# TensorE warm-up matmuls ahead of the first adjacency pieces in a two-layer graph kernel

A Trainium2 kernel in raw Bass, reviewed for correctness before it was run.

## The reference

~~~python
import numpy as np
import jax
import jax.numpy as jnp
def _softmax(x, axis=-1):
    return jax.nn.softmax(x, axis=axis)
def _gelu(x):
    return jax.nn.gelu(x, approximate=True)
def _silu(x):
    return jax.nn.silu(x)
def _sigmoid(x):
    return jax.nn.sigmoid(x)
def _layernorm(x, axis=-1, eps=1e-05):
    m = jnp.mean(x, axis=axis, keepdims=True)
    v = jnp.var(x, axis=axis, keepdims=True)
    return (x - m) / jnp.sqrt(v + eps)
def _scatter_add(tgt, idx, src, axis=0):
    return tgt.at[idx].add(src)
def _segment_sum(src, seg, n):
    return jax.ops.segment_sum(src, seg, n)
kernel_name = 'mk_adj_resnorm_d2_adj_r2_572398'
def setup_inputs(seed: int=0):
    np.random.seed(seed)
    _w = jnp.asarray
    def _rec_inputs():
        import jax
        import jax.numpy as jnp
        _gk = jax.random.key(seed)
        x = -0.0002928 + 1 * jax.random.normal(jax.random.fold_in(_gk, 1), (4096, 256), jnp.float32)
        _a = jax.random.bernoulli(jax.random.fold_in(_gk, 2), 0.000488281, (4096, 4096))
        _a = jnp.logical_or(_a, jnp.eye(4096, dtype=bool))
        _af = _a.astype(jnp.float32)
        _af = _af * jax.random.uniform(jax.random.fold_in(_gk, 3), (4096, 4096), jnp.float32, 0.05, 1)
        adj = _af
        return (x, adj)
    x, adj = _rec_inputs()
    def _L0_gnn_setup():
        import jax, jax.numpy as jnp
        import numpy as np
        N = 4096
        IN_F = 256
        OUT_F = 256
        key = jax.random.key(seed)
        k1, k2, k3, k4 = jax.random.split(key, 4)
        input = jax.random.normal(k1, (N, IN_F), dtype=jnp.float32)
        adj = jax.random.uniform(k2, (N, N), dtype=jnp.float32)
        W = jax.random.normal(k3, (OUT_F, IN_F), dtype=jnp.float32) / np.sqrt(IN_F)
        b = jax.random.normal(k4, (OUT_F,), dtype=jnp.float32) * 0.01
        return {'input': input, 'adj': adj, 'W': W, 'b': b}
    _L0_gnn_all = _L0_gnn_setup()
    _L0_gnn_in = {k: v for k, v in _L0_gnn_all.items() if k in ('W', 'b')}
    del _L0_gnn_all
    def _L1_gnn_setup():
        import jax, jax.numpy as jnp
        import numpy as np
        EPS = 1e-08
        key = jax.random.key(seed)
        k1, k2, k3, k4 = jax.random.split(key, 4)
        N, IN, OUT = (4096, 256, 256)
        x = jax.random.normal(k1, (N, IN), dtype=jnp.float32)
        adj = jax.random.uniform(k2, (N, N), dtype=jnp.float32)
        W = jax.random.normal(k3, (OUT, IN), dtype=jnp.float32) * (1.0 / np.sqrt(IN))
        b = jax.random.normal(k4, (OUT,), dtype=jnp.float32) * 0.01
        return {'x': x, 'adj': adj, 'W': W, 'b': b}
    _L1_gnn_all = _L1_gnn_setup()
    _L1_gnn_in = {k: v for k, v in _L1_gnn_all.items() if k in ('W', 'b')}
    del _L1_gnn_all
    return {'x': x, 'adj': adj, 'L0_gnn_W': _L0_gnn_in['W'], 'L0_gnn_b': _L0_gnn_in['b'], 'L1_gnn_W': _L1_gnn_in['W'], 'L1_gnn_b': _L1_gnn_in['b']}
def reference(x, adj, L0_gnn_W, L0_gnn_b, L1_gnn_W, L1_gnn_b):
    import jax
    import jax.numpy as jnp
    def _L0_gnn_ref(input, adj, W, b):
        import jax, jax.numpy as jnp
        import numpy as np
        N = 4096
        IN_F = 256
        OUT_F = 256
        h = jnp.einsum('ni,oi->no', input, W) + b
        return adj @ h
    def _L1_gnn_ref(x, adj, W, b):
        import jax, jax.numpy as jnp
        import numpy as np
        EPS = 1e-08
        deg = adj.sum(axis=1)
        dis = (deg + EPS) ** (-0.5)
        a_norm = dis[:, None] * adj * dis[None, :]
        h = a_norm @ x
        return h @ W.T + b
    x = _layernorm(x + _L0_gnn_ref(x, adj, L0_gnn_W, L0_gnn_b), axis=-1)
    x = _layernorm(x + _L1_gnn_ref(x, adj, L1_gnn_W, L1_gnn_b), axis=-1)
    return x
_drawn_inputs = setup_inputs
def setup_inputs(seed=0):
    import zlib
    import numpy as np
    out = dict(_drawn_inputs(seed))
    spreads = {}
    factors = {'L0_gnn_b': 6.01, 'L1_gnn_b': 8.0}
    for name, (base, spread) in spreads.items():
        noise = np.random.default_rng([zlib.crc32(name.encode()), seed]).standard_normal(out[name].shape)
        drawn = base * np.exp(spread * noise) if base else spread * noise
        out[name] = jnp.asarray(drawn.astype(out[name].dtype))
    for name, factor in factors.items():
        out[name] = (out[name] * factor).astype(out[name].dtype)
    return out
~~~

## The kernel before

This version passed the check below.

~~~python
from contextlib import ExitStack
import concourse.bass as bass
from concourse import mybir
F32 = mybir.dt.float32
F32R = mybir.dt.float32r
ALU = mybir.AluOpType
ACT = mybir.ActivationFunctionType
P = 128
N = 4096
F = 256
LAYERS = 2
FH = F // P
WIDE = 512
ROWS = N // WIDE
IB = WIDE // P
JB = 4
CH = N // P // JB
RAW = 4
SPLIT = 2
LN_EPS = 1e-5
DEG_EPS = 1e-8
EARLY = 2
assert EARLY == SPLIT and CH % RAW == 0 and CH % SPLIT == 0 and IB == JB
def same(g, n):
    return isinstance(g, int) and g == n
def graph_layers(nc, x, adj_t, w_t, biases, out):
    x_v = x.rearrange("(k j p) f -> k p j f", p=P, j=JB)
    out_v = out.rearrange("(r b p) f -> r p b f", p=P, b=IB)
    with ExitStack() as ctx:
        def sb(name, shape, dt=F32):
            return ctx.enter_context(nc.sbuf_tensor(name, shape, dt))
        def psum(name, shape):
            return ctx.enter_context(nc.psum_tensor(name, shape, F32))
        def sem(name):
            return ctx.enter_context(nc.semaphore(name))
        rows = sb("rows", [P, N // P, F])
        feat_hi = sb("feat_hi", [P, N // P, F], F32R)
        feat_lo = sb("feat_lo", [P, N // P, F], F32R)
        raw = sb("raw", [P, RAW, JB * WIDE])
        adj_hi = sb("adj_hi", [P, SPLIT, JB * WIDE], F32R)
        adj_lo = sb("adj_lo", [P, SPLIT, JB * WIDE], F32R)
        deg_acc = sb("deg_acc", [P, JB * WIDE])
        deg_part = sb("deg_part", [P, WIDE])
        gath_hi = sb("gath_hi", [P, FH * WIDE], F32R)
        gath_lo = sb("gath_lo", [P, FH * WIDE], F32R)
        w_hi = sb("w_hi", [P, LAYERS, FH * F], F32R)
        w_lo = sb("w_lo", [P, LAYERS, FH * F], F32R)
        bias = sb("bias", [P, LAYERS, F])
        summed = sb("summed", [P, IB, F])
        done = sb("done", [P, IB, F])
        w_raw = done[:, :, :].rearrange("p (l h) o -> p l (h o)", l=LAYERS)
        ones = sb("ones", [P, 1])
        eps = sb("eps", [P, 2])
        stats = sb("stats", [P, IB, 6])
        mean_var = sb("mean_var", [P, IB, 2])
        root = sb("root", [P, 2, IB])
        rstd = sb("rstd", [P, IB])
        shift = sb("shift", [P, IB])
        dis = sb("dis", [P, N // P])
        gathered = psum("gathered", [P, 2, FH * WIDE])
        lin = psum("lin", [P, IB, F])
        deg = psum("deg", [P, IB])
        raw_loaded = [sem(f"raw_loaded{s}") for s in range(RAW)]
        x_loaded = [sem(f"x_loaded{k}") for k in range(EARLY, CH)]
        piece_loaded = [sem(f"piece_loaded{q}") for q in range(EARLY * JB)]
        w_loaded = sem("w_loaded")
        bias_loaded = sem("bias_loaded")
        out_stored = sem("out_stored")
        hi_ready = sem("hi_ready")
        lo_ready = sem("lo_ready")
        hi_used = sem("hi_used")
        chunk_used = sem("chunk_used")
        feat_hi_ready = sem("feat_hi_ready")
        feat_lo_ready = sem("feat_lo_ready")
        piece_hi_ready = sem("piece_hi_ready")
        piece_feat_lo_ready = sem("piece_feat_lo_ready")
        piece_lo_ready = sem("piece_lo_ready")
        w_hi_ready = sem("w_hi_ready")
        w_lo_ready = sem("w_lo_ready")
        constants_ready = sem("constants_ready")
        deg_added = sem("deg_added")
        deg_folded = sem("deg_folded")
        deg_part_ready = sem("deg_part_ready")
        deg_ready = sem("deg_ready")
        gath_hi_ready = sem("gath_hi_ready")
        gath_lo_ready = sem("gath_lo_ready")
        lin_ready = sem("lin_ready")
        lin_read = sem("lin_read")
        row_summed = sem("row_summed")
        row_stats = sem("row_stats")
        row_moments = sem("row_moments")
        root_ready = sem("root_ready")
        rstd_ready = sem("rstd_ready")
        shift_ready = sem("shift_ready")
        rows_done = sem("rows_done")
        half_summed = sem("half_summed")
        half_hi_ready = sem("half_hi_ready")
        residual_ready = sem("residual_ready")
        block_done = sem("block_done")
        last_lin = [lin[:, 0, :], lin[:, 2, :], gathered[:, 0, 0:F], gathered[:, 0, WIDE:WIDE + F]]
        def half(t, s, h, n):
            return t[:, s, h * n:(h + 1) * n]
        def piece_ready(engine, of_pieces, of_chunks, q):
            if q % JB < JB - 1:
                engine.wait_ge(of_pieces, q - q // JB + 1)
            else:
                engine.wait_ge(of_chunks, q // JB + 1)
        with nc.Block() as block:
            @block.sync
            def _(sp):
                def load_chunk(g, row, k):
                    sp.dma_start(raw[:, k % RAW, :].rearrange("p (j i) -> p j i", j=JB),
                                 adj_t[row, k]).then_inc(raw_loaded[k % RAW], 16)
                def load_row_layer0(g):
                    for k in range(CH):
                        before = k - RAW
                        if before >= 1:
                            sp.wait_ge(deg_added, (CH - 1) * g + before)
                        elif before == 0:
                            sp.wait_ge(deg_added, (CH - 1) * g + 1)
                        else:
                            sp.wait_ge(deg_added, (CH - 1) * (g - 1) + before + CH)
                        load_chunk(g, g, k)
                def load_row_layer1(g, store):
                    for k in range(CH):
                        sp.wait_ge(lo_ready, CH * g + k - RAW + 1)
                        load_chunk(g, g - ROWS, k)
                        if store and k == 1:
                            store_row(g - 2)
                def store_row(g):
                    sp.wait_ge(rows_done, g + 1)
                    sp.dma_start(out_v[g - ROWS], done[:, :, :]).then_inc(out_stored, 16)
                for q in range(EARLY * JB):
                    k, j = divmod(q, JB)
                    sp.dma_start(rows[:, q, :], x_v[k, :, j, :]).then_inc(piece_loaded[q], 16)
                    sp.dma_start(half(raw, k, j, WIDE), adj_t[0, k, :, j, :]).then_inc(piece_loaded[q], 16)
                for k in range(EARLY, CH):
                    sp.dma_start(rows[:, k * JB:(k + 1) * JB, :], x_v[k]).then_inc(x_loaded[k - EARLY], 16)
                    if k >= RAW:
                        sp.wait_ge(deg_added, max(k - RAW, 1))
                    load_chunk(0, 0, k)
                    if k == 5:
                        sp.dma_start(w_raw, w_t.rearrange("l p h o -> p l (h o)")).then_inc(w_loaded, 16)
                        sp.dma_start(bias[:, :, :], biases.partition_broadcast(P)).then_inc(bias_loaded, 16)
                with sp.Fori(1, ROWS) as g:
                    load_row_layer0(g)
                for k in range(CH):
                    if k < RAW:
                        sp.wait_ge(deg_added, (CH - 1) * (ROWS - 1) + k - RAW + CH)
                    else:
                        sp.wait_ge(lo_ready, CH * ROWS + k - RAW + 1)
                    load_chunk(ROWS, 0, k)
                load_row_layer1(ROWS + 1, store=False)
                with sp.Fori(ROWS + 2, 2 * ROWS) as g:
                    load_row_layer1(g, store=True)
                store_row(2 * ROWS - 2)
                for b in range(IB):
                    sp.wait_ge(block_done, b + 1)
                    sp.dma_start(out_v[ROWS - 1, :, b, :], done[:, b, :]).then_inc(out_stored, 16)
                sp.wait_ge(out_stored, 16 * (ROWS - 1 + IB))
            @block.scalar
            def _(act):
                def split_chunk(g, k):
                    act.wait_ge(raw_loaded[k % RAW], 16 * (CH // RAW * g + k // RAW + (k % RAW >= EARLY)))
                    if not (isinstance(g, int) and CH * g + k < SPLIT):
                        act.wait_ge(hi_used, CH * g + k - SPLIT + 1)
                        act.wait_ge(lo_ready, CH * g + k - SPLIT + 1)
                    nc.scalar.copy(adj_hi[:, k % SPLIT, :], raw[:, k % RAW, :]).then_inc(hi_ready, 1)
                def split_gathered(g):
                    act.wait_ge(chunk_used, CH * (g + 1))
                    if not same(g, 0):
                        act.wait_ge(lin_ready, IB * g)
                    nc.scalar.copy(gath_hi[:, :], gathered[:, g % 2, :]).then_inc(gath_hi_ready, 1)
                def normalise(g, row, layer):
                    act.wait_ge(shift_ready, g + 1)
                    if layer == 1 and not same(g, ROWS):
                        act.wait_ge(out_stored, 16 * (g - ROWS))
                    for b in range(IB):
                        into = rows[:, row * IB + b, :] if layer == 0 else done[:, b, :]
                        last = nc.scalar.activation(into, summed[:, b, :], ACT.Identity,
                                                    bias=shift[:, b:b + 1], scale=rstd[:, b:b + 1])
                    last.then_inc(rows_done, 1)
                def roots(g, layer):
                    act.wait_ge(row_moments, IB * (g + 1))
                    if layer == 0:
                        nc.scalar.activation(root[:, 1, :], deg[:, :], ACT.Sqrt, bias=eps[:, 1:2])
                    nc.scalar.activation(root[:, 0, :], mean_var[:, :, 1], ACT.Sqrt,
                                         bias=eps[:, 0:1]).then_inc(root_ready, 1)
                def row(g, layer):
                    for k in range(CH):
                        if k == 1:
                            split_gathered(g - 1)
                        if k == 5:
                            roots(g - 1, layer)
                        split_chunk(g, k)
                        if k == 5:
                            normalise(g - 1, g - 1 - layer * ROWS, layer)
                def split_w(layer):
                    nc.scalar.copy(w_hi[:, layer, :], w_raw[:, layer, :]).then_inc(w_hi_ready, 1)
                for q in range(EARLY * JB):
                    k, j = divmod(q, JB)
                    act.wait_ge(piece_loaded[q], 32)
                    feat = nc.scalar.copy(feat_hi[:, q, :], rows[:, q, :])
                    adjacency = nc.scalar.copy(half(adj_hi, k, j, WIDE), half(raw, k, j, WIDE))
                    if j < JB - 1:
                        adjacency.then_inc(piece_hi_ready, 1)
                    else:
                        feat.then_inc(feat_hi_ready, 1)
                        adjacency.then_inc(hi_ready, 1)
                for k in range(EARLY, CH):
                    act.wait_ge(x_loaded[k - EARLY], 16)
                    blocks = slice(k * JB, (k + 1) * JB)
                    nc.scalar.copy(feat_hi[:, blocks, :], rows[:, blocks, :]).then_inc(feat_hi_ready, 1)
                    split_chunk(0, k)
                    if k == 6:
                        act.wait_ge(w_loaded, 16)
                        split_w(0)
                act.wait_ge(constants_ready, 1)
                row(1, 0)
                with act.Fori(2, ROWS) as g:
                    row(g, 0)
                for k in range(CH):
                    if k == 1:
                        split_gathered(ROWS - 1)
                    act.wait_ge(rows_done, k + 1)
                    act.wait_ge(chunk_used, CH * (ROWS - 1) + k + 1)
                    for j in range(k * JB, (k + 1) * JB):
                        last = nc.scalar.activation(feat_hi[:, j, :], rows[:, j, :], ACT.Copy,
                                                    scale=dis[:, j:j + 1])
                    last.then_inc(feat_hi_ready, 1)
                    if k == 5:
                        roots(ROWS - 1, 0)
                    split_chunk(ROWS, k)
                    if k == 2:
                        split_w(1)
                    if k == 5:
                        normalise(ROWS - 1, ROWS - 1, 0)
                row(ROWS + 1, 1)
                with act.Fori(ROWS + 2, 2 * ROWS) as g:
                    row(g, 1)
                g = 2 * ROWS - 1
                act.wait_ge(lin_ready, IB * g)
                for h in range(FH):
                    act.wait_ge(half_summed, h + 1)
                    nc.scalar.copy(gath_hi[:, h * WIDE:(h + 1) * WIDE],
                                   half(gathered, g % 2, h, WIDE)).then_inc(half_hi_ready, 1)
                for b in range(IB + 1):
                    if b < IB:
                        act.wait_ge(row_moments, IB * g + b + 1)
                        nc.scalar.activation(root[:, 0, b:b + 1], mean_var[:, b, 1:2], ACT.Sqrt,
                                             bias=eps[:, 0:1]).then_inc(root_ready, 1)
                    if b == 0:
                        act.wait_ge(out_stored, 16 * (ROWS - 1))
                    else:
                        act.wait_ge(shift_ready, g + b)
                        nc.scalar.activation(done[:, b - 1, :], summed[:, b - 1, :], ACT.Identity,
                                             bias=shift[:, b - 1:b], scale=rstd[:, b - 1:b]
                                             ).then_inc(block_done, 1)
            @block.vector
            def _(dve):
                def split_chunk(g, k):
                    dve.wait_ge(hi_ready, CH * g + k + 1)
                    if not (isinstance(g, int) and CH * g + k < SPLIT):
                        dve.wait_ge(chunk_used, CH * g + k - SPLIT + 1)
                    nc.vector.tensor_tensor(adj_lo[:, k % SPLIT, :], raw[:, k % RAW, :],
                                            adj_hi[:, k % SPLIT, :].bitcast(F32),
                                            ALU.subtract).then_inc(lo_ready, 1)
                def add_degrees(g, k):
                    if k == 1:
                        if not same(g, 0):
                            dve.wait_ge(deg_part_ready, g)
                        nc.vector.tensor_tensor(deg_acc[:, :], raw[:, 0, :], raw[:, 1, :],
                                                ALU.add).then_inc(deg_added, 1)
                    elif k > 1:
                        dve.wait_ge(deg_added, (CH - 1) * g + k - 1)
                        nc.vector.tensor_tensor(deg_acc[:, :], deg_acc[:, :], raw[:, k % RAW, :],
                                                ALU.add).then_inc(deg_added, 1)
                def fold_degrees(g):
                    dve.wait_ge(deg_added, (CH - 1) * (g + 1))
                    nc.vector.tensor_tensor(deg_acc[:, 0:2 * WIDE], deg_acc[:, 0:2 * WIDE],
                                            deg_acc[:, 2 * WIDE:4 * WIDE], ALU.add).then_inc(deg_folded, 1)
                    dve.wait_ge(deg_folded, g + 1)
                    if not same(g, 0):
                        dve.wait_ge(deg_ready, g)
                    nc.vector.tensor_tensor(deg_part[:, :], deg_acc[:, 0:WIDE],
                                            deg_acc[:, WIDE:2 * WIDE], ALU.add).then_inc(deg_part_ready, 1)
                def split_gathered(g):
                    dve.wait_ge(gath_hi_ready, g + 1)
                    nc.vector.tensor_tensor(gath_lo[:, :], gathered[:, g % 2, :], gath_hi[:, :].bitcast(F32),
                                            ALU.subtract).then_inc(gath_lo_ready, 1)
                def sum_rows(g, row, layer, blocks):
                    if blocks[0] == 0 and not same(g, 0):
                        dve.wait_ge(rows_done, g)
                    if blocks[0] == 0 and layer == 0:
                        dve.wait_ge(deg_ready, g + 1)
                    for b in blocks:
                        dve.wait_ge(lin_ready, IB * g + b + 2 - b % 2)
                        if layer == 0:
                            nc.vector.scalar_tensor_tensor(
                                summed[:, b, :], bias[:, 0, :], deg[:, b:b + 1], lin[:, b, :],
                                ALU.mult, ALU.add).then_inc(lin_read, 1)
                        else:
                            nc.vector.scalar_tensor_tensor(
                                summed[:, b, :], lin[:, b, :], dis[:, bass.ds(row * IB + b, 1)],
                                rows[:, row * IB + b, :], ALU.mult, ALU.add).then_inc(lin_read, 1)
                    for b in blocks:
                        dve.wait_ge(lin_read, IB * g + b + 1)
                        other = rows[:, row * IB + b, :] if layer == 0 else bias[:, 1, :]
                        nc.vector.tensor_tensor(summed[:, b, :], summed[:, b, :], other,
                                                ALU.add).then_inc(row_summed, 1)
                    for b in blocks:
                        dve.wait_ge(row_summed, IB * g + b + 1)
                        nc.vector.bn_stats(stats[:, b, :], summed[:, b, :]).then_inc(row_stats, 1)
                def stats_written(g):
                    dve.wait_ge(row_stats, IB * (g + 1))
                def moments(g):
                    for b in range(IB):
                        nc.vector.bn_aggr(mean_var[:, b, :], stats[:, b, :]).then_inc(row_moments, 1)
                def scales(g, row, layer):
                    dve.wait_ge(root_ready, g + 1)
                    if layer == 0:
                        nc.vector.reciprocal(dis[:, bass.ds(row * IB, IB)], root[:, 1, :])
                    nc.vector.reciprocal(rstd[:, :], root[:, 0, :]).then_inc(rstd_ready, 1)
                    dve.wait_ge(rstd_ready, g + 1)
                    nc.vector.scalar_tensor_tensor(shift[:, :], mean_var[:, :, 0], -1.0, rstd[:, :],
                                                   ALU.mult, ALU.mult).then_inc(shift_ready, 1)
                def row(g, layer, features=False):
                    degrees = layer == 0
                    for k in range(CH):
                        if features:
                            split_features(k)
                        if k == 4:
                            stats_written(g - 1)
                        if k == 5:
                            scales(g - 1, g - 1 - layer * ROWS, layer)
                        split_chunk(g, k)
                        if k == 0:
                            if degrees:
                                add_degrees(g - 1, CH - 1)
                            split_gathered(g - 1)
                            if degrees:
                                fold_degrees(g - 1)
                        if k == 2:
                            sum_rows(g - 1, g - 1 - layer * ROWS, layer, range(0, IB // 2))
                        if k == 3:
                            sum_rows(g - 1, g - 1 - layer * ROWS, layer, range(IB // 2, IB))
                        if k == 4:
                            moments(g - 1)
                        if k > 0 and degrees and not features:
                            add_degrees(g, k - 1)
                def split_features(k):
                    dve.wait_ge(feat_hi_ready, CH + k + 1)
                    for j in range(k * JB, (k + 1) * JB):
                        last = nc.vector.scalar_tensor_tensor(
                            feat_lo[:, j, :], rows[:, j, :], dis[:, j:j + 1], feat_hi[:, j, :].bitcast(F32),
                            ALU.mult, ALU.subtract)
                    last.then_inc(feat_lo_ready, 1)
                nc.vector.memset(ones[:, :], 1.0)
                nc.vector.memset(eps[:, 0:1], LN_EPS)
                nc.vector.memset(eps[:, 1:2], DEG_EPS).then_inc(constants_ready, 1)
                for q in range(EARLY * JB):
                    k, j = divmod(q, JB)
                    piece_ready(dve, piece_hi_ready, hi_ready, q)
                    feat = nc.vector.tensor_tensor(feat_lo[:, q, :], rows[:, q, :], feat_hi[:, q, :].bitcast(F32),
                                                   ALU.subtract)
                    adjacency = nc.vector.tensor_tensor(half(adj_lo, k, j, WIDE), half(raw, k, j, WIDE),
                                                        half(adj_hi, k, j, WIDE).bitcast(F32), ALU.subtract)
                    feat.then_inc(piece_feat_lo_ready if j < JB - 1 else feat_lo_ready, 1)
                    adjacency.then_inc(piece_lo_ready if j < JB - 1 else lo_ready, 1)
                def split_w(layer):
                    dve.wait_ge(w_hi_ready, layer + 1)
                    nc.vector.tensor_tensor(w_lo[:, layer, :], w_raw[:, layer, :], w_hi[:, layer, :].bitcast(F32),
                                            ALU.subtract).then_inc(w_lo_ready, 1)
                def split_x(k):
                    blocks = slice(k * JB, (k + 1) * JB)
                    dve.wait_ge(feat_hi_ready, k + 1)
                    nc.vector.tensor_tensor(feat_lo[:, blocks, :], rows[:, blocks, :],
                                            feat_hi[:, blocks, :].bitcast(F32),
                                            ALU.subtract).then_inc(feat_lo_ready, 1)
                add_degrees(0, 1)
                split_x(EARLY)
                for k in range(EARLY, CH):
                    split_chunk(0, k)
                    if k > EARLY:
                        add_degrees(0, k - 1)
                    if k < CH - 1:
                        split_x(k + 1)
                split_w(0)
                dve.wait_ge(bias_loaded, 16)
                row(1, 0)
                with dve.Fori(2, ROWS) as g:
                    row(g, 0)
                row(ROWS, 0, features=True)
                split_w(1)
                row(ROWS + 1, 1)
                with dve.Fori(ROWS + 2, 2 * ROWS) as g:
                    row(g, 1)
                g = 2 * ROWS - 1
                for b in range(IB):
                    last = nc.vector.tensor_tensor(rows[:, N // P - IB + b, :], rows[:, N // P - IB + b, :],
                                                   bias[:, 1, :], ALU.add)
                last.then_inc(residual_ready, 1)
                for h in range(FH):
                    dve.wait_ge(half_hi_ready, h + 1)
                    columns = slice(h * WIDE, (h + 1) * WIDE)
                    nc.vector.tensor_tensor(gath_lo[:, columns], half(gathered, g % 2, h, WIDE),
                                            gath_hi[:, columns].bitcast(F32),
                                            ALU.subtract).then_inc(gath_lo_ready, 1)
                dve.wait_ge(residual_ready, 1)
                dve.wait_ge(rows_done, g)
                for b in range(IB + 2):
                    if b < IB:
                        dve.wait_ge(lin_ready, IB * g + b + 1)
                        nc.vector.scalar_tensor_tensor(
                            summed[:, b, :], last_lin[b], dis[:, N // P - IB + b:N // P - IB + b + 1],
                            rows[:, N // P - IB + b, :], ALU.mult, ALU.add).then_inc(row_summed, 1)
                    if 1 <= b < IB + 1:
                        dve.wait_ge(row_summed, IB * g + b)
                        nc.vector.bn_stats(stats[:, b - 1, :], summed[:, b - 1, :]).then_inc(row_stats, 1)
                    if 2 <= b < IB + 2:
                        dve.wait_ge(root_ready, g + b - 1)
                        nc.vector.reciprocal(rstd[:, b - 2:b - 1], root[:, 0, b - 2:b - 1]).then_inc(rstd_ready, 1)
                    if 1 <= b < IB + 1:
                        dve.wait_ge(row_stats, IB * g + b)
                        nc.vector.bn_aggr(mean_var[:, b - 1, :], stats[:, b - 1, :]).then_inc(row_moments, 1)
                    if 2 <= b < IB + 2:
                        dve.wait_ge(rstd_ready, g + b - 1)
                        nc.vector.scalar_tensor_tensor(shift[:, b - 2:b - 1], mean_var[:, b - 2, 0:1], -1.0,
                                                       rstd[:, b - 2:b - 1], ALU.mult,
                                                       ALU.mult).then_inc(shift_ready, 1)
            @block.tensor
            def _(pe):
                def product(parity, h, k, j, feat, adjacency, start=False, stop=False):
                    return nc.tensor.matmul(half(gathered, parity, h, WIDE), half(feat, k * JB + j, h, P),
                                            half(adjacency, k % SPLIT, j, WIDE), start=start, stop=stop)
                def chunk(g, parity, k):
                    pe.wait_ge(hi_ready, CH * g + k + 1)
                    if isinstance(g, int) and g % ROWS == 0:
                        pe.wait_ge(feat_hi_ready, CH * (g // ROWS) + k + 1)
                        pe.wait_ge(feat_lo_ready, CH * (g // ROWS) + k + 1)
                    for j in range(JB):
                        for h in range(FH):
                            product(parity, h, k, j, feat_lo, adj_hi, start=(k == 0 and j == 0))
                    pe.wait_ge(lo_ready, CH * g + k + 1)
                    for j in range(JB):
                        for h in range(FH):
                            last_hi = product(parity, h, k, j, feat_hi, adj_hi)
                            last = product(parity, h, k, j, feat_hi, adj_lo, stop=(k == CH - 1 and j == JB - 1))
                    last_hi.then_inc(hi_used, 1)
                    last.then_inc(chunk_used, 1)
                def linear_half(b, h, layer, into):
                    columns = slice(h * WIDE + b * P, h * WIDE + (b + 1) * P)
                    for gath, w in ((gath_hi, w_hi), (gath_hi, w_lo), (gath_lo, w_hi)):
                        last = nc.tensor.matmul(into, gath[:, columns], half(w, layer, h, F),
                                                start=(h == 0 and gath is gath_hi and w is w_hi),
                                                stop=(h == FH - 1 and gath is gath_lo))
                    return last
                def linear(g, layer, into):
                    for b in range(IB):
                        for h in range(FH):
                            last = linear_half(b, h, layer, into[b])
                        last.then_inc(lin_ready, 1)
                def degrees(g):
                    if same(g, 0):
                        pe.wait_ge(constants_ready, 1)
                    else:
                        pe.wait_ge(root_ready, g)
                    pe.wait_ge(deg_part_ready, g + 1)
                    for b in range(IB):
                        last = nc.tensor.matmul(deg[:, b:b + 1], deg_part[:, b * P:(b + 1) * P], ones[:, :],
                                                start=True, stop=True)
                    last.then_inc(deg_ready, 1)
                def finish(g, layer):
                    if same(g, 0):
                        pe.wait_ge(w_lo_ready, 1)
                    else:
                        pe.wait_ge(lin_read, IB * g)
                    pe.wait_ge(gath_hi_ready, g + 1)
                    pe.wait_ge(gath_lo_ready, g + 1)
                    linear(g, layer, [lin[:, b, :] for b in range(IB)])
                def row(g, parity, layer):
                    chunk(g, parity, 0)
                    finish(g - 1, layer)
                    if layer == 0:
                        degrees(g - 1)
                    for k in range(1, CH):
                        chunk(g, parity, k)
                for q in range(EARLY * JB):
                    k, j = divmod(q, JB)
                    for feat, adjacency, ready, of_chunk in (
                            (feat_hi, adj_hi, piece_hi_ready, hi_ready),
                            (feat_lo, adj_hi, piece_feat_lo_ready, feat_lo_ready),
                            (feat_hi, adj_lo, piece_lo_ready, lo_ready)):
                        piece_ready(pe, ready, of_chunk, q)
                        for h in range(FH):
                            last = product(0, h, k, j, feat, adjacency, start=(q == 0 and ready is piece_hi_ready))
                        if j == JB - 1 and ready is piece_feat_lo_ready:
                            last.then_inc(hi_used, 1)
                    if j == JB - 1:
                        last.then_inc(chunk_used, 1)
                for k in range(EARLY, CH):
                    chunk(0, 0, k)
                row(1, 1, 0)
                with pe.Fori(2, ROWS, 2) as g:
                    row(g, 0, 0)
                    row(g + 1, 1, 0)
                row(ROWS, 0, 0)
                pe.wait_ge(w_lo_ready, 2)
                with pe.Fori(ROWS + 1, 2 * ROWS - 1, 2) as g:
                    row(g, 1, 1)
                    row(g + 1, 0, 1)
                g = 2 * ROWS - 1
                chunk(g, 1, 0)
                finish(g - 1, 1)
                for k in range(1, CH - 1):
                    chunk(g, 1, k)
                pe.wait_ge(hi_ready, CH * (g + 1))
                pe.wait_ge(lo_ready, CH * (g + 1))
                for h in range(FH):
                    for j in range(JB):
                        product(1, h, CH - 1, j, feat_lo, adj_hi)
                        product(1, h, CH - 1, j, feat_hi, adj_hi)
                        last = product(1, h, CH - 1, j, feat_hi, adj_lo, stop=(j == JB - 1))
                    last.then_inc(half_summed, 1)
                pe.wait_ge(lin_read, IB * g)
                for h in range(FH):
                    pe.wait_ge(half_hi_ready, h + 1)
                    pe.wait_ge(gath_lo_ready, g + h + 1)
                    for b in range(IB):
                        last = linear_half(b, h, 1, last_lin[b])
                        if h == FH - 1:
                            last.then_inc(lin_ready, 1)
def kernel(x, adj, L0_gnn_W, L0_gnn_b, L1_gnn_W, L1_gnn_b):
    import numpy as np
    import concourse.bacc as bacc
    from concourse.bass_utils import run_bass_kernel_spmd
    adj_t = np.ascontiguousarray(
        np.asarray(adj).reshape(ROWS, WIDE, CH, JB, P).transpose(0, 2, 4, 3, 1))
    w_t = np.ascontiguousarray(np.stack(
        [np.asarray(w).T.reshape(FH, P, F).transpose(1, 0, 2) for w in (L0_gnn_W, L1_gnn_W)]))
    arrays = {
        "x": np.ascontiguousarray(x), "adj_t": adj_t, "w_t": w_t,
        "biases": np.stack([np.asarray(L0_gnn_b), np.asarray(L1_gnn_b)]),
    }
    nc = bacc.Bacc("TRN2", target_bir_lowering=False, num_devices=1)
    args = [nc.dram_tensor(n, a.shape, mybir.dt.from_np(a.dtype), kind="ExternalInput").ap()
            for n, a in arrays.items()]
    out = nc.dram_tensor("out", (N, F), F32, kind="ExternalOutput").ap()
    graph_layers(nc, *args, out)
    got = run_bass_kernel_spmd(nc, [arrays], core_ids=[0])
    return got.results[0]["out"]
~~~

## The change

The tensor engine's clock is gated when idle and rises after a few microseconds of sustained work, while this kernel's first matmuls must wait for the first DMA pieces. The change fills that wait with `WARM_UP = 7` dummy matmuls of 512 columns, so the real products start on a warmer array. To save SBUF, the operands are the first 512 columns of slot `SPLIT - 1` of `adj_lo`, which VectorE fills with 1.0 at the start and which chunk 1 needs only later. The results go to a PSUM tensor of their own, `warm_up`, that nothing reads.

~~~diff
--- before.py
+++ after.py
@@ -16,8 +16,9 @@
 JB = 4
 CH = N // P // JB
 RAW = 4
 SPLIT = 2
+WARM_UP = 7
 LN_EPS = 1e-5
 DEG_EPS = 1e-8
 EARLY = 2
 assert EARLY == SPLIT and CH % RAW == 0 and CH % SPLIT == 0 and IB == JB
@@ -59,8 +60,9 @@
         dis = sb("dis", [P, N // P])
         gathered = psum("gathered", [P, 2, FH * WIDE])
         lin = psum("lin", [P, IB, F])
         deg = psum("deg", [P, IB])
+        warm_up = psum("warm_up", [P, WIDE])
         raw_loaded = [sem(f"raw_loaded{s}") for s in range(RAW)]
         x_loaded = [sem(f"x_loaded{k}") for k in range(EARLY, CH)]
         piece_loaded = [sem(f"piece_loaded{q}") for q in range(EARLY * JB)]
         w_loaded = sem("w_loaded")
@@ -354,8 +356,9 @@
                         last = nc.vector.scalar_tensor_tensor(
                             feat_lo[:, j, :], rows[:, j, :], dis[:, j:j + 1], feat_hi[:, j, :].bitcast(F32),
                             ALU.mult, ALU.subtract)
                     last.then_inc(feat_lo_ready, 1)
+                nc.vector.memset(half(adj_lo, SPLIT - 1, 0, WIDE).bitcast(F32), 1.0)
                 nc.vector.memset(ones[:, :], 1.0)
                 nc.vector.memset(eps[:, 0:1], LN_EPS)
                 nc.vector.memset(eps[:, 1:2], DEG_EPS).then_inc(constants_ready, 1)
                 for q in range(EARLY * JB):
@@ -484,8 +487,12 @@
                     if layer == 0:
                         degrees(g - 1)
                     for k in range(1, CH):
                         chunk(g, parity, k)
+                pe.wait_ge(constants_ready, 1)
+                for _ in range(WARM_UP):
+                    nc.tensor.matmul(warm_up[:, :], half(adj_lo, SPLIT - 1, 0, P), half(adj_lo, SPLIT - 1, 0, WIDE),
+                                     start=True, stop=True)
                 for q in range(EARLY * JB):
                     k, j = divmod(q, JB)
                     for feat, adjacency, ready, of_chunk in (
                             (feat_hi, adj_hi, piece_hi_ready, hi_ready),
~~~

## The check

The check is the build for the chip, then a run in the instruction-level simulator with its race detector on. The run must end, and the outputs must be finite and agree with the reference within bounds. The ways it can end:

A. it passes
B. a data race: two accesses to the same memory (SBUF, PSUM or DRAM) that nothing orders, a PSUM bank conflict among them
C. a semaphore race: a wait that different increments can meet, or an increment or clear that is not ordered with a wait and can change what the wait sees
D. deadlock or hang: instructions wait on each other for ever, whether the build finds the cycle, the simulator stops, or the run times out
E. NaN or inf turns up in an output or on the way
F. wrong values: finite, but they differ from the reference by more than the check allows
G. a read of memory that was never written or still holds another tile's data, or an access out of bounds
H. the build refuses the kernel: no space, an operand or instruction that the hardware rules do not allow, or a check of the builder such as low-precision accumulation
I. the chip stops the program with an error

## The review, before the run

**Operands of the warm-up.** VectorE fills `half(adj_lo, SPLIT - 1, 0, WIDE)`, which is `adj_lo[:, 1, 0:512]`. The warm-up reads columns 0:128 as stationary and 0:512 as moving, so every byte read has been written. The memset carries no semaphore. Three later memsets follow it in VectorE's queue, and the last increments `constants_ready`, on which PE waits. `ones` already relied on the same chain. The read-after-write side is closed.

**Reuse of that slot.** The region is not scratch. In VectorE's early loop, q = 4 gives k = 1, j = 0, and `nc.vector.tensor_tensor(half(adj_lo, k, j, WIDE), ...)` writes exactly `adj_lo[:, 1, 0:512]`. That write must come after all seven warm-up matmuls have read the region.

- VectorE's wait at q = 4 is `piece_ready(dve, piece_hi_ready, hi_ready, q)`. It resolves to `piece_hi_ready >= 4 - 1 + 1 = 4`.
- `piece_hi_ready` is raised only by ScalarE, after `act.wait_ge(piece_loaded[q], 32)`.
- `piece_loaded` is raised only by SP's DMAs. In the first eight pieces SP waits on nothing.
- The chain is therefore DMA to ScalarE to VectorE, and PE is not in it.
- VectorE's earlier instructions, the four memsets and pieces 0 to 3, contain no wait on a PE semaphore either.
- VectorE's first wait on PE is in `split_chunk(0, 2)`, `dve.wait_ge(chunk_used, CH * g + k - SPLIT + 1)`, value 1. That comes after q = 4 to 7.
- The warm-up matmuls increment nothing themselves.

This leaves a write-after-read between PE and VectorE that nothing orders.

By time it looks harmless. Seven 512-column matmuls at 1.2 GHz take about 3 µs if each is a single pass. Piece 4 arrives after roughly 5 × 384 KiB plus a fixed DMA cost, around 7 µs. Elapsed time is not an order, though, and a detector that follows semaphores has no edge between the two accesses. This place deserves the least trust. An increment on the last warm-up matmul, with a VectorE wait before q = 4, would close it. So would a scratch operand of its own.

**Same-engine rewrite.** The memset and the q = 4 write of the same bytes are both on VectorE, in order, with several instructions between them. No wait between them covers the memset, so this pair is not closed either.

**PSUM.** `gathered` takes 8 KiB (4 banks), `lin` 4 KiB (2 banks), `deg` 16 bytes and `warm_up` 2 KiB. If `deg` is rounded up to a bank the total is exactly 8 banks. If the allocator packs by bytes, `warm_up` would start 16 bytes into a bank and a 512-column output would cross it. The Trainium skill's "PSUM — Partial Sum Buffer" limits a matmul output to one bank, so that case would be refused. Bank rounding is the likelier behaviour.

**Accumulation bits.** Each warm-up matmul has `start=True` and writes only `warm_up`. With a bank of its own it clears no bits that belong to `gathered`, `lin` or `deg`. All seven writes are on PE, in order.

**Dtype.** The memset writes float32 through `.bitcast(F32)`, and the matmul reads the same bytes as float32r. The value 1.0 needs no rounding. A builder rule on the producer's dtype could still object, which is a smaller risk.

**Semaphore counts.** `constants_ready` still gets one increment. PE waits for 1 at the start and again in `degrees(0)`, and ScalarE waits for 1 before `row(1, 0)`. All agree. No other count changes.

**Deadlock.** VectorE's memsets depend on nothing, so PE's new wait is always met.

**Numerics.** Each warm-up output is 128.0 and is never read. If the timing holds, `adj_lo` gets its real contents before PE uses it, because PE waits `piece_lo_ready` at q = 4.

Chances: A 9%, B 74%, C 1%, D 1%, E 1%, F 1%, G 1%, H 11%, I 1%.

Forecast: B

## The result

The version failed with a data race.

~~~text
RaceCondition: Single-core race (core 0)
WRITE(adj_lo) without proper synchronization with prior op READ(adj_lo) which is PE instruction #7, but this WRITE is only synchronized with PE instructions through #0.
Prior Instruction I-1484 :  PE Matmult out=[dt.float32@warm_up_set:[[512, 128], [1, 512]]] in=[dt.float32r@adj_lo_set+2048:[[4096, 128], [1, 512]], dt.float32r@adj_lo_set+2048:[[4096, 128], [1, 128]]] start_tensor_calc=True stop_tensor_calc=True tile_size=(128, 128) tile_position=(0, 0) 
Current Instruction I-788 : DVE TensorTensor out=[dt.float32r@adj_lo_set+2048:[[4096, 128], [1, 512]]] in=[dt.float32@raw_set+2048:[[8192, 128], [1, 512]], dt.float32@adj_hi_set+2048:[[4096, 128], [1, 512]]] op=AluOpType.subtract  update:S[piece_lo_ready]++1
~~~

## The repair

A later version passed the same check. Against the failing version:

~~~diff
--- before.py
+++ after.py
@@ -357,7 +357,7 @@
                             feat_lo[:, j, :], rows[:, j, :], dis[:, j:j + 1], feat_hi[:, j, :].bitcast(F32),
                             ALU.mult, ALU.subtract)
                     last.then_inc(feat_lo_ready, 1)
-                nc.vector.memset(half(adj_lo, SPLIT - 1, 0, WIDE).bitcast(F32), 1.0)
+                nc.vector.memset(gath_lo[:, 0:WIDE].bitcast(F32), 1.0)
                 nc.vector.memset(ones[:, :], 1.0)
                 nc.vector.memset(eps[:, 0:1], LN_EPS)
                 nc.vector.memset(eps[:, 1:2], DEG_EPS).then_inc(constants_ready, 1)
@@ -490,7 +490,7 @@
                         chunk(g, parity, k)
                 pe.wait_ge(constants_ready, 1)
                 for _ in range(WARM_UP):
-                    nc.tensor.matmul(warm_up[:, :], half(adj_lo, SPLIT - 1, 0, P), half(adj_lo, SPLIT - 1, 0, WIDE),
+                    nc.tensor.matmul(warm_up[:, :], gath_lo[:, 0:P], gath_lo[:, 0:WIDE],
                                      start=True, stop=True)
                 for q in range(EARLY * JB):
                     k, j = divmod(q, JB)
~~~

## Which parts matter

Each of these was run through the same check:

- only the part of the repair at lines 360 to 360 (from `nc.vector.memset(half(adj_lo, SPLIT - 1, 0, WIDE).bitcast(F32), 1.0)`) of the failing version: read memory that it had not written, or went out of bounds ("RuntimeError: Attempt to read data for sbuf tensor adj_lo (id: 11) accessed memory that's uninitialized")
- only the part of the repair at lines 493 to 493 (from `nc.tensor.matmul(warm_up[:, :], half(adj_lo, SPLIT - 1, 0, P), half(ad`) of the failing version: read memory that it had not written, or went out of bounds ("RuntimeError: Attempt to read data for sbuf tensor gath_lo (id: 15) accessed memory that's uninitialized")

## Why

**The fault.** The warm-up matmuls borrow memory whose owner is not told when they have finished. They read

`half(adj_lo, SPLIT - 1, 0, P), half(adj_lo, SPLIT - 1, 0, WIDE)`

which is `adj_lo[:, 1, 0:512]`. Each slot holds `JB * WIDE` = 2048 elements, so this region starts at element 2048. That is the `adj_lo_set+2048` in both matmul operands of the message.

The current instruction is a VectorE subtract with output `adj_lo_set+2048`, 512 columns wide, input `raw_set+2048`, and the update `S[piece_lo_ready]++1`. Only the early piece loop raises `piece_lo_ready`. Slot 1 with column offset 0 means k = 1, j = 0, so this is trip q = 4:

`adjacency = nc.vector.tensor_tensor(half(adj_lo, k, j, WIDE), half(raw, k, j, WIDE),`

**Why nothing orders the two.** Before q = 4, VectorE waits for `piece_hi_ready` at 1, 2 and 3 (q = 0 to 2), `hi_ready` at 1 (q = 3) and `piece_hi_ready` at 4 (q = 4). ScalarE raises all of these after `act.wait_ge(piece_loaded[q], 32)`. The DMAs of the first eight pieces raise `piece_loaded`, and SP waits for nothing before issuing them.

TensorE is nowhere in that chain, and the warm-up matmuls increment nothing. VectorE's first wait on a TensorE semaphore is `chunk_used >= 1` in `split_chunk(0, 2)`, after q = 7. So VectorE may write the region while a warm-up matmul is still reading it. The tool says this as "only synchronized with PE instructions through #0", against a prior read at #7. The exact numbering of TensorE instructions is not shown, but seven warm-up matmuls fit it.

The opposite direction was sound. The memset is ordered before the warm-up through `constants_ready`. It is also on VectorE itself, ahead of the q = 4 write, but no wait between them covers it.

**The repair.** Both changed lines move the operand to `gath_lo[:, 0:WIDE]`. The first other write of `gath_lo` is `split_gathered(0)` on VectorE in `row(1, 0)`. It waits for `gath_hi_ready >= 1`. ScalarE raises that only after `act.wait_ge(chunk_used, CH * (g + 1))`, which is `chunk_used >= 8`. TensorE reaches 8 at the end of chunk 7 of row 0, behind the warm-up in its own queue. The Trainium skill's "TensorE: Matmul & The Clock Gate" states that matmuls complete in program order, so that increment proves the warm-up reads are over.

This is a cure, not a silencing. An ordering that already existed now covers the borrowed bytes, and no wait was added.

**The parts.** Both lines are needed, as one pair. With only line 360 changed, the memset fills `gath_lo` while the matmuls read unwritten `adj_lo`. With only line 493 changed, the matmuls read unwritten `gath_lo`. Each run stopped on an uninitialised read, so neither shows by itself whether the race is gone. By the code, moving the matmul's operands (line 493) removes the reported race, and moving the memset (line 360) keeps those operands written and also takes it off the bytes of the q = 4 write.

Keeping `adj_lo` should also work, with an increment on the last warm-up matmul and a VectorE wait for it before q = 4. Not run.

**Not settled.** No run shows whether the two accesses overlapped in simulated time. The message reports missing order, not overlap. No run shows whether the warm-up saves time.

## On a chip

By the code, this race could not change the output: only the operands of the warm-up matmuls can be disturbed, their result goes to `warm_up`, which nothing reads, and the real contents of `adj_lo` come from VectorE and are awaited through `piece_lo_ready`. The Trainium skill's "Trainium Architecture — The Big Picture" calls unsynchronised access to the same memory a real hazard, but here the bytes at risk feed a discarded result. No run on a chip is shown.

## The review in hindsight

The review named the right pair of accesses and the right letter. The deciding step was to treat the borrowed slot as live ("The region is not scratch"), find its next writer at q = 4, and walk that writer's waits back: "The chain is therefore DMA to ScalarE to VectorE, and PE is not in it." It also noted that the warm-up matmuls increment nothing. The tool's "through #0" is the same finding.

One sentence carries a condition it does not need: "If the timing holds, `adj_lo` gets its real contents before PE uses it". Its conclusion does not depend on timing, as the wait it goes on to cite shows. TensorE waits for the semaphore that the q = 4 write raises. Through the reported race, only the discarded warm-up result is exposed. The harmlessness follows from data flow, yet the review also leaned on an estimate of 3 µs against 7 µs.

The 11% on H came from PSUM packing and float32r production. The failing version was built and reached the race detector, and the repaired version passed with the same `warm_up` tensor and a memset of the same bitcast form. Neither doubt was the cause.

## What to carry to other kernels

When new work borrows a buffer that is idle at the time, find the buffer's next writer and follow that writer's waits back to an increment that fires after the borrowing reads have completed. If none exists and the writer is on another engine, expect the detector to report a race, even when the borrowed result is thrown away. A buffer whose next write already waits for a later instruction of the borrowing engine to complete is a candidate, as `gath_lo` was here; check also that it holds no live data when it is borrowed and that the initialising write is ordered before the reads. Move the initialising write together with the reads: each half alone failed on uninitialised memory.
